# A change to a kernel

A Trainium2 kernel in raw Bass. Each change is traced through the code before it is run; then its result is given, and at the end why.

## The inputs

From the reference program:

~~~python
kernel_name = 'mk_gnn_preln_d4_gnn_r32_636da7'
~~~

The reference program's inputs, by name, type and shape:

~~~text
x: float32 [3125, 32]
src: int32 [100000]
dst: int32 [100000]
edge_attr_3: float32 [100000, 3]
edge_attr_32: float32 [100000, 32]
edge_weight: float32 [100000]
L0_gnn_u: float32 [1, 8]
L0_gnn_W1: float32 [128, 64]
L0_gnn_b1: float32 [128]
L0_gnn_gamma: float32 [128]
L0_gnn_beta: float32 [128]
L0_gnn_W2: float32 [32, 128]
L0_gnn_b2: float32 [32]
L1_gnn_w1: float32 [1, 64]
L1_gnn_b1: float32 [64]
L1_gnn_w2: float32 [64, 384]
L1_gnn_b2: float32 [384]
L3_gnn_gammas: float32 [3, 32]
L3_gnn_betas: float32 [3, 32]
~~~

## The kernel

This version passes the check below. Parts that the changes do not touch are left out, as marked.

~~~python
from contextlib import ExitStack
from math import sqrt
import concourse.bass as bass
from concourse import mybir
ALU = mybir.AluOpType
ACT = mybir.ActivationFunctionType
F32 = mybir.dt.float32
BF16 = mybir.dt.bfloat16
I32 = mybir.dt.int32
AX = mybir.AxisListType.X
P = 128
NODES, EDGES, FEAT = 3125, 100000, 32
NA = -(-NODES // P)
NP = NA * P
LAST = NODES - (NA - 1) * P
CH = -(-EDGES // (16 * P)) * 16
STEPS = CH // 4
PAIRS = CH // 2
PARTS = (2, 4)
HI = [-(-NA // n) for n in PARTS]
A_LO = 13
KEPT = 9
RING = NA - KEPT
HID0, HID1 = 128, 64
MSG = 34
ROW = 96
ZERO_PIECES = 20
BEHIND = 3
FULL = 28
TOGETHER = STEPS - BEHIND + 4 * FULL
EARLY = TOGETHER + 3 * (STEPS // 4 - FULL)
NCOL = [(n, min(512, NP - n)) for n in range(0, NP, 512)]
EPS = 1e-5
ALPHA = 0.9
BIG = NP * NP
def ds(start, size):
    if isinstance(start, int):
        return slice(start, start + size)
    return bass.ds(start, size)
def gnn_program(nc, x_in, src_in, dst_in, srcT_in, dstT_in, ea3_in, ea32_in, ew_in, ewT_in,
                w1T_in, b1_in, gamma_in, beta_in, w2T_in, b2_in, l1w1_in, l1b1_in, l1w2_in, l1b2_in,
                gam3_in, bet3_in, out):
    with ExitStack() as ctx:
        def sb(name, shape, dt=F32):
            return ctx.enter_context(nc.sbuf_tensor(name, shape, dt))
        def sem(name):
            return ctx.enter_context(nc.semaphore(name))
        adj_w = nc.dram_tensor("adj_w", [BIG + 2 * P, 1], F32, kind="Internal").ap()
        adj_c = nc.dram_tensor("adj_c", [BIG + 2 * P, 1], F32, kind="Internal").ap()
        keys_dram = nc.dram_tensor("keys_dram", [CH, P], F32, kind="Internal").ap()
        feat_dram = nc.dram_tensor("feat_dram", [NP, ROW], F32, kind="Internal").ap()
# ... lines 52 to 56 left out
        spare = sb("spare", [P, 2])
        ones_bf = sb("ones_bf", [P, 1], BF16)
        ones_f = sb("ones_f", [P, P])
        zero_bf = sb("zero_bf", [P, 512], BF16)
        valid = sb("valid", [P, NA])
        kept = sb("kept", [P, KEPT, NP])
        kept_all = kept[:, :, :].rearrange("p k n -> p (k n)")
        placed = [0]
        def edge(*dims, dt=F32, parts=P):
            n = 1
            for d in dims:
                n *= d
            words = n // 2 if dt == BF16 else n
            lo = placed[0]
            placed[0] += words
            assert placed[0] <= KEPT * NP
            v = kept_all[0:parts, lo:lo + words]
            if dt != F32:
                v = v.bitcast(dt)
            if len(dims) == 1:
                return v
            names = ["d%d" % i for i in range(len(dims))]
            return v.rearrange("p (%s) -> p %s" % (" ".join(names), " ".join(names)), **dict(zip(names, dims)))
        src_i = edge(CH, dt=I32)
# ... lines 81 to 90 left out
        sc_idx = edge(CH)
        sc_val = edge(PAIRS, 2, 2)
        add_to = sb("add_to", [P, 2, 2], I32)
        add_val = sb("add_val", [P, 2, 2, 2])
        count_to = sb("count_to", [P, 2], I32)
        count_val = sb("count_val", [P, 2])
        late_idx = sb("late_idx", [P, 2 * (PAIRS - EARLY)])
        late_val = sb("late_val", [P, PAIRS - EARLY, 2])
        pause = sb("pause", [1, 4])
        take_from = sb("take_from", [P, 2, 4], I32)
# ... lines 101 to 109 left out
        gath = edge(2, 4, ROW)
# ... lines 111 to 130 left out
        zn = sb("zn", [P, NA, FEAT])
# ... lines 132 to 136 left out
        fsum = sb("fsum", [P, 6, FEAT])
        bnst = sb("bnst", [P, len(NCOL), 6])
        bnagg = sb("bnagg", [P, 6])
        zring = sb("zring", [P, 8, FEAT])
        big = sb("big", [P, 4, NP])
        zeros = big[:, 0, :]
# ... lines 143 to 155 left out
        prod_all = prod[:, :, :, :].rearrange("p q k n -> p (q k n)")
        srcT = prod_all[0:112, 0:7 * P].bitcast(I32)
# ... lines 158 to 160 left out
        aggT = prod_all[:, 0:NP]
        ps = ctx.enter_context(nc.psum_tensor("ps", [P, 8, 512], F32))
# ... lines 163 to 165 left out
        s_zeroed = sem("adj_zeroed")
# ... lines 167 to 175 left out
        s_gath = [sem(f"gath{q}") for q in range(2)]
# ... lines 177 to 181 left out
        s_idx = sem("scatter_rows_ready")
        s_addto = sem("add_rows_placed")
        s_addval = sem("add_values_placed")
        s_cntto = sem("count_rows_placed")
        s_cntval = sem("count_values_placed")
        s_late = sem("late_counts_kept")
        s_take = sem("gather_rows_placed")
        s_aw = sem("adj_w_added")
        s_ac = sem("adj_c_added")
# ... lines 191 to 200 left out
        s_terms = sem("terms_ready")
# ... lines 202 to 217 left out
        s_z = sem("z_ready")
        s_zr = sem("zring_ready")
        s_blk = [sem(f"adj_block{q}") for q in range(4)]
        s_kept = sem("kept_blocks")
        s_mm = sem("block_used")
        s_aggc = sem("agg_copied")
        s_agga = sem("agg_copied_act")
        s_turn = sem("agg_turned")
        s_fs = sem("feature_sums")
        s_fsp = sem("feature_sums_in_psum")
        s_fin = sem("result_ready")
        s_out = sem("out_stored")
        def steps(eng, body):
            for s in range(2):
                body(s, s, 0)
            with eng.Fori(1, STEPS // 2 - 1) as t:
                for q in range(2):
                    body(t * 2 + q, q, t)
            for s in range(STEPS - 2, STEPS):
                body(s, s % 2, s // 2)
        def first(s, n=2):
            return isinstance(s, int) and s < n
        def is_last(s, n=1):
            return isinstance(s, int) and s >= STEPS - n
        def part_sums(n, part, width, rows=None):
            per_bank = PARTS[n] // 2
            c0 = part % per_bank * HI[n] * width
            return ps[:, part // per_bank, c0:c0 + (HI[n] if rows is None else rows) * width]
        block = ctx.enter_context(nc.Block())
        @block.sync
        def _(sp):
# ... lines 249 to 266 left out
            def load_keys(d, q):
                if not first(d):
                    sp.wait_ge(s_gap, 2 * (d - 1))
                row = keys_dram[ds(2 * d, 2), :].rearrange("(o c) p -> o (c p)", o=1)
                sp.dma_start(keyrow[:, q, :], row.broadcast_to([P, 2 * P])).then_inc(s_krow[q], 16)
            def load0(s, q, t):
                load_keys(s, q)
                if not first(s):
                    sp.wait_ge(s_prod[0], 4 * (s - 1))
                sp.dma_start(attr[:, q, :, :].rearrange("p k f -> p (k f)"),
                             ea32_in[:, ds(s * (4 * FEAT), 4 * FEAT)]).then_inc(s_attr[q], 16)
            steps(sp, load0)
            sp.wait_ge(s_table, 1)
            sp.dma_start(feat_dram.rearrange("(a b) r -> b a r", b=P), table).then_inc(s_feat, 16)
            def load1(s, q, t):
                load_keys(s + STEPS, q)
                if not first(s):
                    sp.wait_ge(s_hid, s - 1)
                row = ewT_in[ds(4 * s, 4), :].rearrange("(o c) p -> o (c p)", o=1)
                sp.dma_start(wrow[:, q, :], row.broadcast_to([HID1, 4 * P])).then_inc(s_wrow[q], 16)
            steps(sp, load1)
            sp.wait_ge(s_aw, 32 * PAIRS)
            sp.wait_ge(s_ac, 32 * EARLY)
            sp.wait_ge(s_late, 1)
            sp.wait_ge(s_feat, 16)
            sp.wait_ge(s_sum[1], CH)
            def load_round(r, adj):
                for i in range(RING):
                    if i >= 12:
                        sp.wait_ge(s_mm, r * NA + (i + KEPT - 3))
                    elif i >= 4 or not first(r, 1):
                        sp.wait_ge(s_mm, r * NA + (i - 3))
                    m = i if i < RING // 2 else i + KEPT
                    sp.dma_start(big[:, i % 4, :], adj[m * P:(m + 1) * P, :]).then_inc(s_blk[i % 4], 16)
            for layer, sums in enumerate((adj_w, adj_c)):
                adj = sums[0:BIG, :].rearrange("(s d) o -> s (d o)", d=NP)
                if layer == 1:
                    sp.wait_ge(s_ac, 32 * PAIRS)
                    sp.wait_ge(s_mm, 2 * NA + RING // 2 + KEPT)
                for c in range(KEPT):
                    m = RING // 2 + c
                    sp.dma_start(kept[:, c, :], adj[m * P:(m + 1) * P, :]).then_inc(s_kept, 16)
                load_round(3 * layer, adj)
                with sp.Fori(3 * layer + 1, 3 * layer + 3) as r:
                    load_round(r, adj)
# ... lines 312 to 317 left out
        def _(pool):
            pool.memset(zeros, 0.0).then_inc(s_zero, 1)
            pool.memset(ident[:, :], 0.0).then_inc(s_const, 1)
            pool.memset(earlier[:, :], 1.0).then_inc(s_const, 1)
# ... lines 322 to 329 left out
            pool.iota(iota_b[:, :], [[1, PARTS[1] * P]], base=0, channel_multiplier=0,
                      allow_small_or_imprecise_dtypes=True).then_inc(s_const, 1)
            pool.iota(iota_a[:, :], [[1, HI[0]]], base=0, channel_multiplier=0,
                      allow_small_or_imprecise_dtypes=True).then_inc(s_const, 1)
            pool.iota(spare[:, :], [[P, 2]], base=BIG, channel_multiplier=1,
                      allow_small_or_imprecise_dtypes=True).then_inc(s_const, 1)
            last_entry = pool.to_reg(BIG + 2 * P - 1)
            last_node = pool.to_reg(NP - 1)
            def snap(v):
                return v if isinstance(v, int) else pool.snap(v)
            def hold_for_waits(n):
                pool.tensor_tensor(pause[:, n:n + 1], spare[0:1, 0:1], spare[0:1, 1:2], ALU.add)
            def add_pair(d, q, kinds=(0, 1)):
                ready, landed = snap(d + 1), snap(d * 32)
                idx, val = sc_idx[:, ds(2 * d, 2)], sc_val[:, ds(d, 1), :, :].rearrange("p d v j -> p (d v) j")
                pool.wait_ge(s_idx, ready)
                pool.tensor_copy(add_to[:, q, :], idx).then_inc(s_addto, 1)
                pool.tensor_copy(add_val[:, q, :, :], val).then_inc(s_addval, 1)
                pool.wait_ge(s_addto, ready)
                pool.wait_ge(s_addval, ready)
                for v in kinds:
                    adj, done = ((adj_c, s_ac), (adj_w, s_aw))[v]
                    if not first(d, 1):
                        pool.wait_ge(done, landed)
                    hold_for_waits(v)
                    for j in range(2):
                        pool.indirect_dma_start(adj, bass.IndirectOffsetOnAxis(ap=add_to[:, q, j:j + 1], axis=0),
                                                add_val[:, q, v, j:j + 1], None, bounds_check=last_entry,
                                                compute_op=ALU.add).then_inc(done, 16)
            def add_counts(d, idx, val):
                n = d - TOGETHER
                placed, landed = snap(n + 1), snap(d * 32)
                pool.wait_ge(s_ac, landed)
                pool.tensor_copy(count_to[:, :], idx).then_inc(s_cntto, 1)
                pool.tensor_copy(count_val[:, :], val).then_inc(s_cntval, 1)
                pool.wait_ge(s_cntto, placed)
                pool.wait_ge(s_cntval, placed)
                hold_for_waits(3)
                for j in range(2):
                    pool.indirect_dma_start(adj_c, bass.IndirectOffsetOnAxis(ap=count_to[:, j:j + 1], axis=0),
                                            count_val[:, j:j + 1], None, bounds_check=last_entry,
                                            compute_op=ALU.add).then_inc(s_ac, 16)
            pool.wait_ge(s_zeroed, 16 * (2 * ZERO_PIECES + 2))
            add_pair(0, 0)
            with pool.Fori(0, (STEPS - BEHIND - 1) // 2) as t:
                add_pair(t * 2 + 1, 1)
                add_pair(t * 2 + 2, 0)
            pool.wait_ge(s_feat, 16)
            def gather(s, q):
                taken = snap(s + 1)
                if not first(s):
                    pool.wait_ge(s_terms, snap(2 * (s - 1)))
                pool.tensor_copy(take_from[:, q, :], src_i[:, ds(4 * s, 4)]).then_inc(s_take, 1)
                pool.wait_ge(s_take, taken)
                hold_for_waits(2)
                for k in range(4):
                    pool.indirect_dma_start(gath[:, q, k, :], None, feat_dram,
                                            bass.IndirectOffsetOnAxis(ap=take_from[:, q, k:k + 1], axis=0),
                                            bounds_check=last_node).then_inc(s_gath[q], 16)
            gather(0, 0)
            def four_steps(t, counts):
                for k in range(4):
                    s, q = t * 4 + k, k % 2
                    if not is_last(s):
                        gather(s + 1, 1 - q)
                    add_pair(s + (STEPS - BEHIND), 1 - q, (0, 1) if counts == 4 else (1,))
                    if k < counts < 4:
                        c = t * 3 + (STEPS - BEHIND + FULL + k)
                        add_counts(c, sc_idx[:, ds(2 * c, 2)],
                                   sc_val[:, ds(c, 1), 0, :].rearrange("p d j -> p (d j)"))
            four_steps(0, 4)
            with pool.Fori(1, FULL) as t:
                four_steps(t, 4)
            with pool.Fori(FULL, STEPS // 4 - 1) as t:
                four_steps(t, 3)
            four_steps(STEPS // 4 - 1, 3)
            for d in range(PAIRS - BEHIND, PAIRS):
                add_pair(d, d % 2, (1,))
            pool.wait_ge(s_late, 1)
            with pool.Fori(0, PAIRS - EARLY) as i:
                add_counts(i + EARLY, late_idx[:, ds(2 * i, 2)], late_val[:, ds(i, 1), :].rearrange("p d j -> p (d j)"))
        @block.scalar
        def _(act):
            act.wait_ge(s_zero, 1)
            act.wait_ge(s_keysd, 16)
            for adj in (adj_w, adj_c):
                act.dma_start(adj[BIG:BIG + 2 * P, :].rearrange("(p c) o -> p (c o)", p=P),
                              zeros[:, 0:2]).then_inc(s_zeroed, 16)
            def zero_piece(t, adj):
                act.dma_start(adj[ds(t * (BIG // ZERO_PIECES), BIG // ZERO_PIECES), :]
                              .rearrange("(p i c) o -> p i (c o)", p=P, i=2),
                              zeros[:, 0:BIG // ZERO_PIECES // P // 2].unsqueeze(1)
                              .broadcast_to([P, 2, BIG // ZERO_PIECES // P // 2])).then_inc(s_zeroed, 16)
            for t in range(2):
                for adj in (adj_w, adj_c):
                    zero_piece(t, adj)
            ln = [0]
            def std():
                ln[0] += 1
                act.wait_ge(s_var, ln[0])
                act.activation(st[:, 3, :], st[:, 2, :], ACT.Sqrt).then_inc(s_std, 1)
# ... lines 431 to 434 left out
            def compare(d, q):
                act.wait_ge(s_krow[q], d * 8 - q * 8 + 16)
                if not first(d, 1):
                    act.wait_ge(s_same, d)
                for i in range(2):
                    act.activation(key_gap[:, i, :], keyrow[:, q, :], ACT.Square, scale=-1.0,
                                   bias=key[:, ds(2 * d + i, 1)]).then_inc(s_gap, 1)
                act.wait_ge(s_gap, 2 * d + 2)
                if not first(d):
                    act.wait_ge(s_ded, d - 1)
                act.activation(same[:, q, :, :], key_gap[:, :, :], ACT.Relu, scale=-1.0,
                               bias=1.0).then_inc(s_same, 1)
            def onehots(n, s, q, bcol):
                wide = PARTS[n] * P
                if not first(s, 1):
                    act.wait_ge(s_oh[n], s)
                for k in range(4):
                    act.activation(dist2[:, k, 0:wide], iota_b[:, 0:wide], ACT.Square, scale=-1.0,
                                   bias=bcol[:, ds(4 * s + k, 1)]).then_inc(s_dist[n], 1)
                act.wait_ge(s_dist[n], 4 * (s + 1))
                if not first(s):
                    act.wait_ge(s_sum[n], 4 * (s - 1))
                act.activation(onehot[:, q, :, 0:wide], dist2[:, :, 0:wide], ACT.Relu, scale=-1.0,
                               bias=1.0).then_inc(s_oh[n], 1)
            act.wait_ge(s_edge, 1)
            def phase0(s, q, t):
                compare(s, q)
                onehots(0, s, q, b_src)
            for q in range(2):
                phase0(q, q, 0)
            with act.Fori(1, ZERO_PIECES - 1) as t:
                for q, adj in enumerate((adj_w, adj_c)):
                    zero_piece(t + 1, adj)
# ... lines 468 to 479 left out
            def phase1(s, q, t):
                compare(s + STEPS, q)
                act.wait_ge(s_wrow[q], 16 * (t + 1))
                if not first(s):
                    act.wait_ge(s_rad, 2 * (s - 1))
                act.activation(hidT[0:HID1, q, :], wrow[:, q, :], ACT.Relu, scale=l1w1[:, 0:1],
                               bias=l1b1[:, 0:1]).then_inc(s_hid, 1)
                if not first(s):
                    act.wait_ge(s_prod[1], 4 * (s - 1))
                act.activation(res[:, q, :, 40:41], wt[:, ds(4 * s, 4)].unsqueeze(2), ACT.Copy).then_inc(s_wcol, 1)
                onehots(1, s, q, b_dst)
            steps(act, phase1)
# ... lines 492 to 495 left out
            for r in range(6):
                act.wait_ge(s_z, r + 1)
                def copy_z(i, half):
                    if not first(i, 1):
                        act.wait_ge(s_mm, NA * r + 8 * i + 4 * half - 4)
                    act.activation(zring[:, 4 * half:4 * half + 4, :], zn[:, ds(8 * i + 4 * half, 4), :],
                                   ACT.Copy).then_inc(s_zr, 1)
                copy_z(0, 0)
                copy_z(0, 1)
                with act.Fori(1, NA // 8) as i:
                    copy_z(i, 0)
                    copy_z(i, 1)
                act.wait_ge(s_mm, NA * r + 20)
                act.activation(zring[:, 0:1, :], zn[:, NA - 1:NA, :], ACT.Copy).then_inc(s_zr, 1)
                act.wait_ge(s_mm, NA * (r + 1))
                for n in (1, 3, 5, 6):
                    c0, w = NCOL[n]
                    act.activation(aggT[:, c0:c0 + w], ps[:, n, 0:w], ACT.Copy).then_inc(s_agga, 1)
                if r == 2:
                    std()
                if r >= 3:
                    act.wait_ge(s_var, 4 + r)
                    act.activation(fsum[:, 3, :], fsum[:, 2, :], ACT.Sqrt).then_inc(s_std, 1)
        @block.tensor
        def _(pe):
            def open_banks(banks):
                for n in banks:
                    mm = pe.matmul(ps[:, n, :], zero_bf[:, 0:P], zero_bf[:, :], start=True, stop=True,
                                   skip_group_check=True)
                return mm
# ... lines 526 to 539 left out
            def scatter(n, s, q, k, width):
                pe.wait_ge(s_oh[n], s + 1)
                pe.wait_ge(s_prod[n], 4 * s + k + 1)
                for part in range(PARTS[n]):
                    mm = pe.matmul(part_sums(n, part, width), onehot[:, q, k, part * P:(part + 1) * P],
                                   prod[:, q, k, 0:HI[n] * width], start=False, stop=False, skip_group_check=True)
                mm.then_inc(s_sum[n], 1)
# ... lines 547 to 549 left out
            def phase0(s, q, t):
                merge(s, q)
                for k in range(4):
                    scatter(0, s, q, k, FEAT)
# ... lines 554 to 574 left out
            def radial(s, q, g):
                pe.wait_ge(s_hid, s + 1)
                if not first(s, 1):
                    pe.wait_ge(s_terms, 2 * s - 1 + g)
                for k in (2 * g, 2 * g + 1):
                    mm = pe.matmul(ps[:, 4 + k, 0:384], hidT[:, q, k * P:(k + 1) * P], w2mix[:, :],
                                   start=True, stop=True)
                mm.then_inc(s_rad, 1)
# ... lines 583 to 585 left out
            def phase1(s, q, t):
                merge(s + STEPS, q)
                if not is_last(s):
                    for g in range(2):
                        radial(s + 1, 1 - q, g)
                for k in range(4):
                    scatter(1, s, q, k, MSG)
            steps(pe, phase1)
            def spmm_round(r, norm):
                pe.wait_ge(s_z, r + 1)
                def block_times_z(m, values):
                    pe.wait_ge(s_zr, r * 7 + (m // 4 + 1))
                    g = 32 * (m % 4)
                    for n, (c0, w) in enumerate(NCOL):
                        mm = pe.matmul(ps[g:g + 32, n, 0:w], zring[:, m % 8, :], values[:, c0:c0 + w],
                                       start=(m < 4), stop=(m >= NA - 4), skip_group_check=True)
                    mm.then_inc(s_mm, 1)
                def ring_block(i):
                    m = i if i < RING // 2 else i + KEPT
                    pe.wait_ge(s_blk[i % 4], r * (RING // 4 * 16) + (i // 4 + 1) * 16)
                    block_times_z(m, big[:, i % 4, :])
                for i in range(RING // 2):
                    ring_block(i)
                pe.wait_ge(s_kept, 16 * KEPT * (2 if norm else 1))
                for c in range(KEPT):
                    block_times_z(RING // 2 + c, kept[:, c, :])
                for i in range(RING // 2, RING):
                    ring_block(i)
                for a in range(NA):
                    if a in (0, 8, 16):
                        pe.wait_ge(s_aggc, r * 3 + (a // 8 + 1))
                    if a in (4, 12, 20, 24):
                        pe.wait_ge(s_agga, r * 4 + {4: 1, 12: 2, 20: 3, 24: 4}[a])
                    bank, col = (7, a) if a < 16 else (0, a - 16)
                    mm = pe.matmul(ps[:, bank, col * FEAT:(col + 1) * FEAT], aggT[:, a * P:(a + 1) * P],
                                   stack_id[:, :], start=True, stop=True)
                mm.then_inc(s_turn, 1)
                if norm:
                    for i in range(2):
                        pe.wait_ge(s_fs, r * 2 - 6 + i + 1)
                        pe.matmul(ps[:, 1, i * FEAT:(i + 1) * FEAT], ones_f[:, :], fsum[:, 0, :],
                                  start=True, stop=True).then_inc(s_fsp, 1)
            with pe.Fori(0, 3) as r:
# ... lines 629 to 632 left out
        def _(dve):
            chain = [0]
            def link(ins):
                chain[0] += 1
                ins.then_inc(s_dve, 1)
                dve.wait_ge(s_dve, chain[0])
            def over_f(t):
                return t.unsqueeze(2).broadcast_to([P, NA, FEAT])
            def over_a(t):
                return t.unsqueeze(1).broadcast_to([P, NA, FEAT])
            V = nc.vector
            jobs = [0]
            def std():
                jobs[0] += 1
                dve.wait_ge(s_std, jobs[0])
            def layernorm():
                link(V.tensor_reduce(st[:, 0, :], x[:, :, :], AX, ALU.add))
                link(V.tensor_scalar(st[:, 1, :], st[:, 0, :], 1.0 / FEAT, None, ALU.mult))
                link(V.tensor_tensor(cen[:, :, :], x[:, :, :], over_f(st[:, 1, :]), ALU.subtract))
                link(V.tensor_tensor(sq[:, :, :], cen[:, :, :], cen[:, :, :], ALU.mult))
                link(V.tensor_reduce(st[:, 0, :], sq[:, :, :], AX, ALU.add))
                V.tensor_scalar(st[:, 2, :], st[:, 0, :], 1.0 / FEAT, EPS, ALU.mult, ALU.add).then_inc(s_var, 1)
                std()
                link(V.reciprocal(st[:, 1, :], st[:, 3, :]))
                link(V.tensor_tensor(sq[:, :, :], cen[:, :, :], over_f(st[:, 1, :]), ALU.mult))
                link(V.tensor_scalar(h[:, :, :], sq[:, :, :], 0.0, None, ALU.max))
# ... lines 659 to 702 left out
            def mark_earlier(d, q):
                dve.wait_ge(s_same, d + 1)
                if not first(d):
                    dve.wait_ge(s_ded, d - 1)
                within = same[:, q, :, :].rearrange("p i (j e) -> p (i j) e", j=2)[:, 0:4:3, :]
                V.tensor_tensor(same_tri[:, q, :, :], within, earlier[:, :].unsqueeze(1).broadcast_to([P, 2, P]),
                                ALU.mult).then_inc(s_tri, 1)
            def entries(d, q):
                dve.wait_ge(s_ded, d + 1)
                if not first(d, 1):
                    dve.wait_ge(s_idx, d)
                m = ps[:, 2 + q, 0:14].rearrange("p (j v) -> p j v", j=2)
                V.tensor_reduce(sc_val[:, ds(d, 1), :, :].rearrange("p d v j -> p (d j) v"),
                                m[:, :, 1:7].rearrange("p j (v i) -> p j v i", i=3), AX, ALU.add)
                V.scalar_tensor_tensor(out=offs[:, :], in0=m[:, :, 0], scalar=0.0, in1=to_spare[:, ds(2 * d, 2)],
                                       op0=ALU.is_gt, op1=ALU.mult).then_inc(s_offs, 1)
            def entry_places(d):
                dve.wait_ge(s_offs, d + 1)
                V.tensor_tensor(sc_idx[:, ds(2 * d, 2)], offs[:, :], key[:, ds(2 * d, 2)],
                                ALU.add).then_inc(s_idx, 1)
            def products(n, s, q, k, acol, rows, width):
                if not first(s):
                    dve.wait_ge(s_sum[n], 4 * s - 8 + k + 1)
                V.scalar_tensor_tensor(
                    out=prod[:, q, k, 0:HI[n] * width].rearrange("p (a m) -> p a m", a=HI[n]),
                    in0=iota_a[:, 0:HI[n]].unsqueeze(2).broadcast_to([P, HI[n], width]),
                    scalar=acol[:, ds(4 * s + k, 1)], in1=rows.unsqueeze(1).broadcast_to([P, HI[n], width]),
                    op0=ALU.is_equal, op1=ALU.mult).then_inc(s_prod[n], 1)
            def phase0(s, q, t):
                mark_earlier(s, q)
                dve.wait_ge(s_attr[q], 16 * (t + 1))
                for k in range(4):
                    products(0, s, q, k, a_src, attr[:, q, k, :], FEAT)
                    if k == 2:
                        entries(s, q)
                entry_places(s)
# ... lines 739 to 765 left out
            Q = w2mix[:, 0:256].rearrange("h (o x) -> h o x", o=16)
            AB = w2mix[:, 256:384].rearrange("h (u x) -> h u x", u=8)
# ... lines 768 to 781 left out
            dve.wait_ge(s_zeroed, 16 * (2 * ZERO_PIECES + 2))
# ... lines 783 to 787 left out
            def phase1(s, q, t):
                dve.wait_ge(s_gath[q], 64 * (t + 1))
                F = gath[:, q, :, :].rearrange("p k (t c) -> p k t c", c=16)
                r3 = rdir[:, ds(4 * s, 4), :]
# ... lines 792 to 803 left out
                for g in range(2):
                    dve.wait_ge(s_rad, 2 * s + g + 1)
                    T = terms[:, g, :, :]
# ... lines 807 to 836 left out
            dve.wait_ge(s_idx, PAIRS)
            V.tensor_copy(late_idx[:, :], sc_idx[:, 2 * EARLY:2 * PAIRS])
            V.tensor_copy(late_val[:, :, :], sc_val[:, EARLY:PAIRS, 0, :]).then_inc(s_late, 1)
# ... lines 840 to 848 left out
            V.tensor_scalar(dinv[:, 0, :], deg[:, :, 0], 1.2e-35, None, ALU.max)
            V.tensor_scalar(dinv[:, 1, :], deg[:, :, 1], 1.0, None, ALU.add).then_inc(s_var, 1)
            std()
            link(V.reciprocal(dinv[:, :, :], dinv[:, :, :]))
# ... lines 853 to 855 left out
            turned = ((0, 16, 7), (16, NA, 0))
            def part(a0, a1, bank):
                return ps[:, bank, 0:(a1 - a0) * FEAT].rearrange("p (a f) -> p a f", f=FEAT)
            def copy_sums(r):
                dve.wait_ge(s_mm, NA * (r + 1))
                for n in (0, 2, 4):
                    V.tensor_copy(aggT[:, n * 512:(n + 1) * 512], ps[:, n, :]).then_inc(s_aggc, 1)
                dve.wait_ge(s_turn, r + 1)
            V.tensor_tensor(zn[:, :, :], h[:, :, :], over_f(dinv[:, 0, :]), ALU.mult).then_inc(s_z, 1)
            link(V.tensor_scalar(cen[:, :, :], h[:, :, :], 1.0 - ALPHA, None, ALU.mult))
            for r in range(3):
# ... lines 867 to 874 left out
                if r < 2:
                    V.tensor_tensor(zn[:, :, :], h[:, :, :], over_f(dinv[:, 0, :]), ALU.mult).then_inc(s_z, 1)
            link(V.tensor_tensor(x[:, :, :], x[:, :, :], h[:, :, :], ALU.add))
            layernorm()
            V.tensor_tensor(zn[:, :, :], h[:, :, :], over_f(dinv[:, 1, :]), ALU.mult).then_inc(s_z, 1)
            def over_nodes(i, r, src):
                V.tensor_reduce(fsum[:, 0, :], src.rearrange("p a f -> p f a"), AX, ALU.add).then_inc(s_fs, 1)
                dve.wait_ge(s_fsp, 2 * (r - 3) + i + 1)
                return ps[:, 1, i * FEAT:(i + 1) * FEAT]
# ... lines 884 to 904 left out
_INS = [("x", (NP, FEAT)), ("src", (P, CH)), ("dst", (P, CH)), ("srcT", (112, 7 * P)), ("dstT", (112, 7 * P)),
# ... lines 906 to 909 left out
def kernel(**inputs):
# ... lines 911 to 914 left out
    def padded(a, rows, fill):
        return _np.concatenate([a, _np.full((rows - a.shape[0],) + a.shape[1:], fill, a.dtype)])
# ... lines 917 to 931 left out
    for name, shape in _INS:
        a = _np.ascontiguousarray(data[name].reshape(shape))
        arrays[f"in_{name}"] = a
        args.append(nc.dram_tensor(f"in_{name}", shape, mybir.dt.from_np(a.dtype), kind="ExternalInput").ap())
    args.append(nc.dram_tensor("out_0", (NODES, FEAT), F32, kind="ExternalOutput").ap())
# ... lines 937 to 940 left out
~~~

## The check

Each version is built for the chip and then run in the instruction-level simulator with its race detector on. The run must end, and the outputs must be finite and agree with the reference within bounds. A version can fail by a data race, a semaphore race, a deadlock, NaN or inf, wrong values, a read of memory that it has not written, or a refusal by the build. The simulator fills memory that was never written with NaN and refuses most reads of bytes that still belong to an earlier tile.

## Change 1, to the kernel above

~~~diff
--- before.py
+++ after.py
@@ -25,10 +25,10 @@
 MSG = 34
 ROW = 96
 ZERO_PIECES = 20
+HALF = NP // 2
+FIRST = 150
 BEHIND = 3
-FULL = 28
-TOGETHER = STEPS - BEHIND + 4 * FULL
-EARLY = TOGETHER + 3 * (STEPS // 4 - FULL)
+ORDER0 = [*range(RING // 2), *range(RING // 2 + KEPT, NA), *range(RING // 2, RING // 2 + KEPT)]
 NCOL = [(n, min(512, NP - n)) for n in range(0, NP, 512)]
 EPS = 1e-5
 ALPHA = 0.9
@@ -45,8 +45,9 @@
             return ctx.enter_context(nc.sbuf_tensor(name, shape, dt))
         def sem(name):
             return ctx.enter_context(nc.semaphore(name))
-        adj_w = nc.dram_tensor("adj_w", [BIG + 2 * P, 1], F32, kind="Internal").ap()
-        adj_c = nc.dram_tensor("adj_c", [BIG + 2 * P, 1], F32, kind="Internal").ap()
+        both = nc.dram_tensor("both", [BIG + 2 * P, 2], F32, kind="Internal").ap()
+        adj_w = nc.dram_tensor("adj_w", [NP, NP], F32, kind="Internal").ap()
+        adj_c = nc.dram_tensor("adj_c", [NP, NP], F32, kind="Internal").ap()
         keys_dram = nc.dram_tensor("keys_dram", [CH, P], F32, kind="Internal").ap()
         feat_dram = nc.dram_tensor("feat_dram", [NP, ROW], F32, kind="Internal").ap()
         ident = sb("ident", [P, P])
@@ -88,16 +89,8 @@
         wt = edge(CH)
         wparts = edge(CH, 7, dt=BF16)
         rdir = edge(CH, 5)
-        sc_idx = edge(CH)
+        sc_idx = edge(CH, dt=I32)
         sc_val = edge(PAIRS, 2, 2)
-        add_to = sb("add_to", [P, 2, 2], I32)
-        add_val = sb("add_val", [P, 2, 2, 2])
-        count_to = sb("count_to", [P, 2], I32)
-        count_val = sb("count_val", [P, 2])
-        late_idx = sb("late_idx", [P, 2 * (PAIRS - EARLY)])
-        late_val = sb("late_val", [P, PAIRS - EARLY, 2])
-        pause = sb("pause", [1, 4])
-        take_from = sb("take_from", [P, 2, 4], I32)
         keyrow = edge(2, 2 * P)
         key_gap = edge(2, 2 * P)
         same = edge(2, 2, 2 * P, dt=BF16)
@@ -154,6 +147,8 @@
         tmp_i = big[:, 3, 0:CH].bitcast(I32)
         wrest = big[:, 3, CH:2 * CH]
         prod_all = prod[:, :, :, :].rearrange("p q k n -> p (q k n)")
+        stage_c = prod_all[:, 0:2 * HALF].rearrange("p (t n) -> p t n", t=2)
+        stage_w = kept[:, KEPT - 1, :].rearrange("p (t n) -> p t n", t=2)
         srcT = prod_all[0:112, 0:7 * P].bitcast(I32)
         dstT = prod_all[0:112, 7 * P:14 * P].bitcast(I32)
         keyT = prod_all[0:112, 14 * P:21 * P]
@@ -180,14 +175,7 @@
         s_ded = sem("merged_ready")
         s_offs = sem("offs_ready")
         s_idx = sem("scatter_rows_ready")
-        s_addto = sem("add_rows_placed")
-        s_addval = sem("add_values_placed")
-        s_cntto = sem("count_rows_placed")
-        s_cntval = sem("count_values_placed")
-        s_late = sem("late_counts_kept")
-        s_take = sem("gather_rows_placed")
-        s_aw = sem("adj_w_added")
-        s_ac = sem("adj_c_added")
+        s_add = sem("entries_added")
         s_dist = [sem(f"p{n}_dist_ready") for n in range(2)]
         s_oh = [sem(f"p{n}_onehot_ready") for n in range(2)]
         s_prod = [sem(f"p{n}_prod_ready") for n in range(2)]
@@ -220,6 +208,12 @@
         s_blk = [sem(f"adj_block{q}") for q in range(4)]
         s_kept = sem("kept_blocks")
         s_mm = sem("block_used")
+        s_half = sem("first_half_used")
+        s_ld = [sem(f"half{q}_loaded") for q in range(4)]
+        s_wcp = sem("w_half_copied")
+        s_ccp = sem("c_half_copied")
+        s_wout = [sem(f"w_half{q}_stored") for q in range(2)]
+        s_cout = [sem(f"c_half{q}_stored") for q in range(2)]
         s_aggc = sem("agg_copied")
         s_agga = sem("agg_copied_act")
         s_turn = sem("agg_turned")
@@ -285,30 +279,42 @@
                 row = ewT_in[ds(4 * s, 4), :].rearrange("(o c) p -> o (c p)", o=1)
                 sp.dma_start(wrow[:, q, :], row.broadcast_to([HID1, 4 * P])).then_inc(s_wrow[q], 16)
             steps(sp, load1)
-            sp.wait_ge(s_aw, 32 * PAIRS)
-            sp.wait_ge(s_ac, 32 * EARLY)
-            sp.wait_ge(s_late, 1)
+            sp.wait_ge(s_add, 32 * PAIRS)
             sp.wait_ge(s_feat, 16)
             sp.wait_ge(s_sum[1], CH)
+            pairs_of = both[0:BIG, :].rearrange("(s d) o -> s (d o)", d=NP)
+            for j in range(2 * NA):
+                i, half = j // 2, j % 2
+                m = ORDER0[i]
+                if j >= 4:
+                    sp.wait_ge(s_mm if half else s_half, i - 1)
+                    sp.wait_ge(s_wcp, j - 3)
+                    sp.wait_ge(s_ccp, j - 3)
+                sp.dma_start(big[:, j % 4, :],
+                             pairs_of[m * P:(m + 1) * P, half * NP:(half + 1) * NP]).then_inc(s_ld[j % 4], 16)
+            sp.wait_ge(s_mm, NA)
+            sp.wait_ge(s_wcp, 2 * NA)
+            sp.wait_ge(s_ccp, 2 * NA)
+            for t in range(2):
+                sp.wait_ge(s_wout[t], 16 * RING)
             def load_round(r, adj):
                 for i in range(RING):
                     if i >= 12:
                         sp.wait_ge(s_mm, r * NA + (i + KEPT - 3))
-                    elif i >= 4 or not first(r, 1):
+                    elif i >= 4 or not first(r):
                         sp.wait_ge(s_mm, r * NA + (i - 3))
                     m = i if i < RING // 2 else i + KEPT
                     sp.dma_start(big[:, i % 4, :], adj[m * P:(m + 1) * P, :]).then_inc(s_blk[i % 4], 16)
-            for layer, sums in enumerate((adj_w, adj_c)):
-                adj = sums[0:BIG, :].rearrange("(s d) o -> s (d o)", d=NP)
-                if layer == 1:
-                    sp.wait_ge(s_ac, 32 * PAIRS)
-                    sp.wait_ge(s_mm, 2 * NA + RING // 2 + KEPT)
-                for c in range(KEPT):
-                    m = RING // 2 + c
-                    sp.dma_start(kept[:, c, :], adj[m * P:(m + 1) * P, :]).then_inc(s_kept, 16)
-                load_round(3 * layer, adj)
-                with sp.Fori(3 * layer + 1, 3 * layer + 3) as r:
-                    load_round(r, adj)
+            load_round(1, adj_w)
+            load_round(2, adj_w)
+            for t in range(2):
+                sp.wait_ge(s_cout[t], 16 * NA)
+            sp.wait_ge(s_mm, 2 * NA + RING // 2 + KEPT)
+            for c in range(KEPT):
+                m = RING // 2 + c
+                sp.dma_start(kept[:, c, :], adj_c[m * P:(m + 1) * P, :]).then_inc(s_kept, 16)
+            with sp.Fori(3, 6) as r:
+                load_round(r, adj_c)
             sp.wait_ge(s_fin, 1)
             sp.dma_start(out[0:(NA - 1) * P, :].rearrange("(a b) f -> b a f", b=P),
                          x[:, 0:NA - 1, :]).then_inc(s_out, 16)
@@ -335,94 +341,52 @@
                       allow_small_or_imprecise_dtypes=True).then_inc(s_const, 1)
             last_entry = pool.to_reg(BIG + 2 * P - 1)
             last_node = pool.to_reg(NP - 1)
-            def snap(v):
-                return v if isinstance(v, int) else pool.snap(v)
-            def hold_for_waits(n):
-                pool.tensor_tensor(pause[:, n:n + 1], spare[0:1, 0:1], spare[0:1, 1:2], ALU.add)
-            def add_pair(d, q, kinds=(0, 1)):
-                ready, landed = snap(d + 1), snap(d * 32)
-                idx, val = sc_idx[:, ds(2 * d, 2)], sc_val[:, ds(d, 1), :, :].rearrange("p d v j -> p (d v) j")
-                pool.wait_ge(s_idx, ready)
-                pool.tensor_copy(add_to[:, q, :], idx).then_inc(s_addto, 1)
-                pool.tensor_copy(add_val[:, q, :, :], val).then_inc(s_addval, 1)
-                pool.wait_ge(s_addto, ready)
-                pool.wait_ge(s_addval, ready)
-                for v in kinds:
-                    adj, done = ((adj_c, s_ac), (adj_w, s_aw))[v]
-                    if not first(d, 1):
-                        pool.wait_ge(done, landed)
-                    hold_for_waits(v)
-                    for j in range(2):
-                        pool.indirect_dma_start(adj, bass.IndirectOffsetOnAxis(ap=add_to[:, q, j:j + 1], axis=0),
-                                                add_val[:, q, v, j:j + 1], None, bounds_check=last_entry,
-                                                compute_op=ALU.add).then_inc(done, 16)
-            def add_counts(d, idx, val):
-                n = d - TOGETHER
-                placed, landed = snap(n + 1), snap(d * 32)
-                pool.wait_ge(s_ac, landed)
-                pool.tensor_copy(count_to[:, :], idx).then_inc(s_cntto, 1)
-                pool.tensor_copy(count_val[:, :], val).then_inc(s_cntval, 1)
-                pool.wait_ge(s_cntto, placed)
-                pool.wait_ge(s_cntval, placed)
-                hold_for_waits(3)
+            def add_pair(d):
+                pool.wait_ge(s_idx, d + 1)
+                if d:
+                    pool.wait_ge(s_add, 32 * d)
                 for j in range(2):
-                    pool.indirect_dma_start(adj_c, bass.IndirectOffsetOnAxis(ap=count_to[:, j:j + 1], axis=0),
-                                            count_val[:, j:j + 1], None, bounds_check=last_entry,
-                                            compute_op=ALU.add).then_inc(s_ac, 16)
-            pool.wait_ge(s_zeroed, 16 * (2 * ZERO_PIECES + 2))
-            add_pair(0, 0)
-            with pool.Fori(0, (STEPS - BEHIND - 1) // 2) as t:
-                add_pair(t * 2 + 1, 1)
-                add_pair(t * 2 + 2, 0)
+                    pool.indirect_dma_start(both,
+                                            bass.IndirectOffsetOnAxis(ap=sc_idx[:, 2 * d + j:2 * d + j + 1], axis=0),
+                                            sc_val[:, d, j, :], None, bounds_check=last_entry,
+                                            compute_op=ALU.add).then_inc(s_add, 16)
+            def gather(s, ks):
+                if s >= 2:
+                    pool.wait_ge(s_terms, 2 * (s - 1))
+                for k in ks:
+                    pool.indirect_dma_start(gath[:, s % 2, k, :], None, feat_dram,
+                                            bass.IndirectOffsetOnAxis(ap=src_i[:, 4 * s + k:4 * s + k + 1], axis=0),
+                                            bounds_check=last_node).then_inc(s_gath[s % 2], 16)
+            pool.wait_ge(s_zeroed, 16 * (2 * ZERO_PIECES + 1))
+            for d in range(FIRST):
+                add_pair(d)
             pool.wait_ge(s_feat, 16)
-            def gather(s, q):
-                taken = snap(s + 1)
-                if not first(s):
-                    pool.wait_ge(s_terms, snap(2 * (s - 1)))
-                pool.tensor_copy(take_from[:, q, :], src_i[:, ds(4 * s, 4)]).then_inc(s_take, 1)
-                pool.wait_ge(s_take, taken)
-                hold_for_waits(2)
-                for k in range(4):
-                    pool.indirect_dma_start(gath[:, q, k, :], None, feat_dram,
-                                            bass.IndirectOffsetOnAxis(ap=take_from[:, q, k:k + 1], axis=0),
-                                            bounds_check=last_node).then_inc(s_gath[q], 16)
-            gather(0, 0)
-            def four_steps(t, counts):
-                for k in range(4):
-                    s, q = t * 4 + k, k % 2
-                    if not is_last(s):
-                        gather(s + 1, 1 - q)
-                    add_pair(s + (STEPS - BEHIND), 1 - q, (0, 1) if counts == 4 else (1,))
-                    if k < counts < 4:
-                        c = t * 3 + (STEPS - BEHIND + FULL + k)
-                        add_counts(c, sc_idx[:, ds(2 * c, 2)],
-                                   sc_val[:, ds(c, 1), 0, :].rearrange("p d j -> p (d j)"))
-            four_steps(0, 4)
-            with pool.Fori(1, FULL) as t:
-                four_steps(t, 4)
-            with pool.Fori(FULL, STEPS // 4 - 1) as t:
-                four_steps(t, 3)
-            four_steps(STEPS // 4 - 1, 3)
-            for d in range(PAIRS - BEHIND, PAIRS):
-                add_pair(d, d % 2, (1,))
-            pool.wait_ge(s_late, 1)
-            with pool.Fori(0, PAIRS - EARLY) as i:
-                add_counts(i + EARLY, late_idx[:, ds(2 * i, 2)], late_val[:, ds(i, 1), :].rearrange("p d j -> p (d j)"))
+            gather(0, range(4))
+            added = FIRST
+            for s in range(STEPS):
+                for g in range(2):
+                    if s + 1 < STEPS:
+                        gather(s + 1, (2 * g, 2 * g + 1))
+                    if added < min(PAIRS, s + STEPS + 1 - BEHIND):
+                        add_pair(added)
+                        added += 1
+            for d in range(added, PAIRS):
+                add_pair(d)
         @block.scalar
         def _(act):
             act.wait_ge(s_zero, 1)
             act.wait_ge(s_keysd, 16)
-            for adj in (adj_w, adj_c):
-                act.dma_start(adj[BIG:BIG + 2 * P, :].rearrange("(p c) o -> p (c o)", p=P),
-                              zeros[:, 0:2]).then_inc(s_zeroed, 16)
-            def zero_piece(t, adj):
-                act.dma_start(adj[ds(t * (BIG // ZERO_PIECES), BIG // ZERO_PIECES), :]
+            act.dma_start(both[BIG:BIG + 2 * P, :].rearrange("(p c) o -> p (c o)", p=P),
+                          zeros[:, 0:4]).then_inc(s_zeroed, 16)
+            def zero_piece(t, half):
+                lo = half * (BIG // 2)
+                act.dma_start(both[ds(t * (BIG // ZERO_PIECES // 2) + lo, BIG // ZERO_PIECES // 2), :]
                               .rearrange("(p i c) o -> p i (c o)", p=P, i=2),
                               zeros[:, 0:BIG // ZERO_PIECES // P // 2].unsqueeze(1)
                               .broadcast_to([P, 2, BIG // ZERO_PIECES // P // 2])).then_inc(s_zeroed, 16)
             for t in range(2):
-                for adj in (adj_w, adj_c):
-                    zero_piece(t, adj)
+                for half in range(2):
+                    zero_piece(t, half)
             ln = [0]
             def std():
                 ln[0] += 1
@@ -463,8 +427,8 @@
             for q in range(2):
                 phase0(q, q, 0)
             with act.Fori(1, ZERO_PIECES - 1) as t:
-                for q, adj in enumerate((adj_w, adj_c)):
-                    zero_piece(t + 1, adj)
+                for q in range(2):
+                    zero_piece(t + 1, q)
                     phase0(t * 2 + q, q, t)
             with act.Fori(ZERO_PIECES - 1, STEPS // 2) as t:
                 for q in range(2):
@@ -493,7 +457,46 @@
             ln[0] += 1
             act.wait_ge(s_var, ln[0])
             act.activation(dinv[:, :, :], dinv[:, :, :], ACT.Sqrt).then_inc(s_std, 1)
-            for r in range(6):
+            def group_z(g):
+                act.activation(zring[:, 4 * (g % 2):4 * (g % 2) + 4, :], zn[:, ORDER0[4 * g]:ORDER0[4 * g] + 4, :],
+                               ACT.Copy).then_inc(s_zr, 1)
+            act.wait_ge(s_z, 1)
+            group_z(0)
+            group_z(1)
+            for j in range(2 * NA):
+                i, half, t = j // 2, j % 2, j % 2
+                m = ORDER0[i]
+                act.wait_ge(s_ld[j % 4], 16 * (j // 4 + 1))
+                if i < RING and j >= 2:
+                    act.wait_ge(s_wout[t], 16 * (j // 2))
+                w_to = stage_w[:, t, :] if i < RING else kept[:, i - RING, half * HALF:(half + 1) * HALF]
+                if i == NA - 1:
+                    act.wait_ge(s_wout[t], 16 * RING)
+                act.activation(w_to, big[:, j % 4, :].rearrange("p (n o) -> p n o", o=2)[:, :, 1],
+                               ACT.Copy).then_inc(s_wcp, 1)
+                if i < RING:
+                    act.wait_ge(s_wcp, j + 1)
+                    act.dma_start(adj_w[m * P:(m + 1) * P, half * HALF:(half + 1) * HALF],
+                                  stage_w[:, t, :]).then_inc(s_wout[t], 16)
+                act.wait_ge(s_ccp, j + 1)
+                act.dma_start(adj_c[m * P:(m + 1) * P, half * HALF:(half + 1) * HALF],
+                              stage_c[:, t, :]).then_inc(s_cout[t], 16)
+                if half and i % 4 == 3:
+                    act.wait_ge(s_mm, i + 1)
+                    if i < 15:
+                        group_z(i // 4 + 2)
+                    elif i == 15:
+                        act.activation(zring[:, 0:1, :], zn[:, ORDER0[NA - 1]:ORDER0[NA - 1] + 1, :],
+                                       ACT.Copy).then_inc(s_zr, 1)
+            def copy_sums(r):
+                act.wait_ge(s_mm, NA * (r + 1))
+                for n in (1, 3, 5, 6):
+                    c0, w = NCOL[n]
+                    act.activation(aggT[:, c0:c0 + w], ps[:, n, 0:w], ACT.Copy).then_inc(s_agga, 1)
+            for t in range(2):
+                act.wait_ge(s_cout[t], 16 * NA)
+            copy_sums(0)
+            for r in range(1, 6):
                 act.wait_ge(s_z, r + 1)
                 def copy_z(i, half):
                     if not first(i, 1):
@@ -507,10 +510,7 @@
                     copy_z(i, 1)
                 act.wait_ge(s_mm, NA * r + 20)
                 act.activation(zring[:, 0:1, :], zn[:, NA - 1:NA, :], ACT.Copy).then_inc(s_zr, 1)
-                act.wait_ge(s_mm, NA * (r + 1))
-                for n in (1, 3, 5, 6):
-                    c0, w = NCOL[n]
-                    act.activation(aggT[:, c0:c0 + w], ps[:, n, 0:w], ACT.Copy).then_inc(s_agga, 1)
+                copy_sums(r)
                 if r == 2:
                     std()
                 if r >= 3:
@@ -602,15 +602,25 @@
                     mm.then_inc(s_mm, 1)
                 def ring_block(i):
                     m = i if i < RING // 2 else i + KEPT
-                    pe.wait_ge(s_blk[i % 4], r * (RING // 4 * 16) + (i // 4 + 1) * 16)
+                    pe.wait_ge(s_blk[i % 4], (r - 1) * (RING // 4 * 16) + (i // 4 + 1) * 16)
                     block_times_z(m, big[:, i % 4, :])
                 for i in range(RING // 2):
                     ring_block(i)
-                pe.wait_ge(s_kept, 16 * KEPT * (2 if norm else 1))
+                if norm:
+                    pe.wait_ge(s_kept, 16 * KEPT)
+                else:
+                    pe.wait_ge(s_wcp, 2 * NA)
                 for c in range(KEPT):
                     block_times_z(RING // 2 + c, kept[:, c, :])
                 for i in range(RING // 2, RING):
                     ring_block(i)
+                turn(r)
+                if norm:
+                    for i in range(2):
+                        pe.wait_ge(s_fs, r * 2 - 6 + i + 1)
+                        pe.matmul(ps[:, 1, i * FEAT:(i + 1) * FEAT], ones_f[:, :], fsum[:, 0, :],
+                                  start=True, stop=True).then_inc(s_fsp, 1)
+            def turn(r):
                 for a in range(NA):
                     if a in (0, 8, 16):
                         pe.wait_ge(s_aggc, r * 3 + (a // 8 + 1))
@@ -620,12 +630,22 @@
                     mm = pe.matmul(ps[:, bank, col * FEAT:(col + 1) * FEAT], aggT[:, a * P:(a + 1) * P],
                                    stack_id[:, :], start=True, stop=True)
                 mm.then_inc(s_turn, 1)
-                if norm:
-                    for i in range(2):
-                        pe.wait_ge(s_fs, r * 2 - 6 + i + 1)
-                        pe.matmul(ps[:, 1, i * FEAT:(i + 1) * FEAT], ones_f[:, :], fsum[:, 0, :],
-                                  start=True, stop=True).then_inc(s_fsp, 1)
-            with pe.Fori(0, 3) as r:
+            pieces = ([(0, 512, 0, 0), (512, 512, 1, 0), (1024, 512, 2, 0), (1536, 64, 3, 0)],
+                      [(0, 448, 3, 64), (448, 512, 4, 0), (960, 512, 5, 0), (1472, 128, 6, 0)])
+            pe.wait_ge(s_z, 1)
+            for j in range(2 * NA):
+                i, half = j // 2, j % 2
+                pe.wait_ge(s_zr, i // 4 + 1)
+                pe.wait_ge(s_ld[j % 4], 16 * (j // 4 + 1))
+                g = 32 * (i % 4)
+                values = big[:, j % 4, :].rearrange("p (n o) -> p n o", o=2)
+                for c0, w, bank, col in pieces[half]:
+                    mm = pe.matmul(ps[g:g + 32, bank, col:col + w], zring[:, i % 8, :], values[:, c0:c0 + w, 1],
+                                   start=(i < 4 and (bank != 3 or not half)), stop=(i >= NA - 4),
+                                   skip_group_check=True)
+                mm.then_inc(s_mm if half else s_half, 1)
+            turn(0)
+            with pe.Fori(1, 3) as r:
                 spmm_round(r, False)
             with pe.Fori(3, 6) as r:
                 spmm_round(r, True)
@@ -712,7 +732,7 @@
                 if not first(d, 1):
                     dve.wait_ge(s_idx, d)
                 m = ps[:, 2 + q, 0:14].rearrange("p (j v) -> p j v", j=2)
-                V.tensor_reduce(sc_val[:, ds(d, 1), :, :].rearrange("p d v j -> p (d j) v"),
+                V.tensor_reduce(sc_val[:, ds(d, 1), :, :].rearrange("p d j v -> p (d j) v"),
                                 m[:, :, 1:7].rearrange("p j (v i) -> p j v i", i=3), AX, ALU.add)
                 V.scalar_tensor_tensor(out=offs[:, :], in0=m[:, :, 0], scalar=0.0, in1=to_spare[:, ds(2 * d, 2)],
                                        op0=ALU.is_gt, op1=ALU.mult).then_inc(s_offs, 1)
@@ -779,7 +799,7 @@
                                       ps[:, bank, 0:(a1 - a0) * 32].rearrange("p (a f) -> p a f", f=32), ALU.add)
             link(ins)
             layernorm()
-            dve.wait_ge(s_zeroed, 16 * (2 * ZERO_PIECES + 2))
+            dve.wait_ge(s_zeroed, 16 * (2 * ZERO_PIECES + 1))
             rows = table.rearrange("p a (t c) -> p a t c", c=16)
             comps = h[:, :, 8:32].rearrange("p a (v i) -> p a i v", i=3)
             V.tensor_copy(rows[:, :, 0, 0:8], h[:, :, 0:8])
@@ -834,9 +854,6 @@
                 for k in range(4):
                     products(1, s, q, k, a_dst, res[:, q, k, 8:42], MSG)
             steps(dve, phase1)
-            dve.wait_ge(s_idx, PAIRS)
-            V.tensor_copy(late_idx[:, :], sc_idx[:, 2 * EARLY:2 * PAIRS])
-            V.tensor_copy(late_val[:, :, :], sc_val[:, EARLY:PAIRS, 0, :]).then_inc(s_late, 1)
             dve.wait_ge(s_sum[1], CH)
             for part in range(PARTS[1]):
                 rows = len(range(part, NA, PARTS[1]))
@@ -863,6 +880,15 @@
                 dve.wait_ge(s_turn, r + 1)
             V.tensor_tensor(zn[:, :, :], h[:, :, :], over_f(dinv[:, 0, :]), ALU.mult).then_inc(s_z, 1)
             link(V.tensor_scalar(cen[:, :, :], h[:, :, :], 1.0 - ALPHA, None, ALU.mult))
+            for j in range(2 * NA):
+                t = j % 2
+                dve.wait_ge(s_ld[j % 4], 16 * (j // 4 + 1))
+                if j >= 2:
+                    dve.wait_ge(s_cout[t], 16 * (j // 2))
+                V.tensor_copy(stage_c[:, t, :],
+                              big[:, j % 4, :].rearrange("p (n o) -> p n o", o=2)[:, :, 0]).then_inc(s_ccp, 1)
+            for t in range(2):
+                dve.wait_ge(s_cout[t], 16 * NA)
             for r in range(3):
                 copy_sums(r)
                 for a0, a1, bank in turned:
~~~

### Trace

1. The diff in order.
- Constants: `HALF`=1600, `FIRST`=150 and `ORDER0` are new; `FULL`, `TOGETHER` and `EARLY` go. NA=25, NP=3200, RING=16, KEPT=9, STEPS=196, PAIRS=392, BIG=10,240,000.
- DRAM: `both` [BIG+256, 2] takes the sums; `adj_w` and `adj_c` become [NP, NP].
- SBUF: `sc_idx` becomes I32, and the staging tiles and `pause` go. `stage_c` lies over `prod_all[:, 0:3200]`, `stage_w` over `kept[:, 8]`.
- Semaphores: `s_add`, `s_half`, `s_ld`, `s_wcp`, `s_ccp`, `s_wout`, `s_cout` are new.
- SP: 50 half-block loads into `big`, then rounds 1 to 5.
- Pool: unrolled scatters and gathers reading `sc_idx` and `src_i` directly.
- ACT: zeroing of `both`, a split loop for round 0 that also fills `zring`, then rounds 1 to 5.
- PE: round 0 in `pieces`, `turn` split out, `s_blk` rebased.
- DVE: `sc_val` layout, zeroed count, late copies gone, a c-split loop.

2. Zeroing. A piece is 256,000 rows of 2, which is 128 x 2 x 2000 elements, and the source slice is `zeros[:, 0:2000]`. Twenty pieces per half cover 5,120,000 rows, which is BIG/2. Issued: 1 spare piece, 4 before the loop, and 18 x 2 in `Fori(1, 19)` with `t + 1` from 2 to 19. That is 41, matching `16 * (2 * ZERO_PIECES + 1)`. Closed.

3. Scatter. `sc_val` is (d, j, v), and the reduce writes `"p d j v -> p (d j) v"`, so `sc_val[:, d, j, :]` is the pair (count, weight). The old kinds gave v=0 to `adj_c` and v=1 to `adj_w`, so column 0 of `both` is c and column 1 is w. Indices stay below 2^24, so the Vector engine's fp32 arithmetic gives exact integers into the I32 output. Each pair waits for `32 * d`, the full count of every earlier scatter. The Trainium skill's DMA page requires that completion wait between accumulates on the same bytes. Closed.

4. Can the Pool order starve the gathers? `gather(s + 1, ...)` needs `s_terms` at 2s. The adds run from 150 by two per step, limited by `added < s + 194`. The largest d in step s is s+193, needing `s_idx` at s+194, reached by phase-1 step s-3 (196 + s - 3 + 1). That step does not depend on gather s+1. The loop covers the remaining pairs and the tail finishes at 391. Closed.

5. The `big` ring in round 0. Load j=4 (i=2, half 0) waits for `s_half` 1, `s_wcp` 1 and `s_ccp` 1: all three readers of load 0. Load j=5 waits for `s_mm` 1. Load j=32 waits for `s_half` 15, `s_wcp` 29 and `s_ccp` 29. Load j=49 waits for `s_mm` 23 and copies at 46. Each covers j-4. `s_ld[j % 4]` at `16 * (j // 4 + 1)` is met by all of that slot's loads so far, since the next load of the slot is held behind its readers. Closed.

6. Staging. `stage_w` half t is rewritten at j after `s_wout[t]` reaches `16 * (j // 2)`, so j=2 waits for 16 and j=31 for 240. For i=24 the target `kept[:, 8, half*HALF...]` is the same bytes as `stage_w[:, half]`, and `s_wout[t] >= 16 * RING` comes before the write. `stage_c` shares `aggT`; ACT and DVE both wait for `s_cout[t]` at 400 before their sum copies. Closed.

7. PSUM pieces. Half 0 fills columns 0 to 1599 and ends in bank 3 columns 0 to 63; half 1 begins at bank 3 column 64 with start off. Does it add onto stale data? The PSUM page of the Trainium skill states that a first matmul clears the bits over the whole bank in the written quadrants. Half 0 of the same i clears bank 3 for quadrant g, so half 1 overwrites. The four i<4 use four different quadrants. Closed.

8. `zring` in round 0. PE requires `pe.wait_ge(s_zr, i // 4 + 1)` and reads `zring[:, i % 8, :]`. Seven fills are needed: groups 0 to 5 (i = 0 to 23), then one block for i=24. `ORDER0` is 0–7, 17–24, 8–16, so each group of four is contiguous. ACT fills groups 0 and 1 first. The later fills run at `half and i % 4 == 3`:
- i=3: `s_mm` 4, group 2 into slots 0–3; `s_zr` 3.
- i=7: `s_mm` 8, group 3 into slots 4–7; `s_zr` 4.
- i=11: `s_mm` 12, group 4 into slots 0–3; `s_zr` 5.
- i=15: `if i < 15` is false, so `elif i == 15` writes `zring[:, 0:1, :]` from block 16; `s_zr` 6.
- i=19 and i=23: only the `s_mm` wait.

Group 5 is never copied, and the final block goes in one group too early.

9. Does anything order the i=15 write against the reader of slot 0? Group 4 belongs to i=16 to 19, and i=16 reads slot 0 in j=32 and j=33. ACT's write waits for `s_mm` 16, meaning only i=0 to 15 are used. PE before j=32 waits for `s_zr` 5, which the group-4 copy already met, and for `s_ld[0]` at 144. That load needs only `s_half` 15, `s_wcp` 29 and `s_ccp` 29, none of which waits for ACT's j=31 work. So neither access waits for the other: ACT overwrites `zring[:, 0]` while PE may read it as its stationary operand. The wait for `s_zr` 6 comes only at i=20, too late. This is a data race on SBUF, independent of values.

10. What follows later. At i=20 to 23 PE passes with `s_zr` 6 and would read group 3's blocks from slots 4–7 as group 5. At i=24 it waits for `s_zr` 7. ACT has made six increments and reaches `copy_sums(0)`, which waits for `s_mm` 25, so neither proceeds. A hang on every schedule would follow if the race did not stop the run.

11. Remaining places. In rounds 1 and 2, `s_blk` is rebased by `(r - 1)` and SP waits for `s_mm` NA, all w and c copies, and both `s_wout` before reloading; those counts agree. The c kept load waits for both `s_cout` and the last use of kept in round 2. `pe.wait_ge(s_wcp, 2 * NA)` covers the kept blocks. `kernel`, `merge` and phase1 are partly left out; nothing in the finding rests on them.

12. Weighing. The unordered slot-0 write and read at i=15/16 come first; the missing seventh `s_zr` increment blocks PE at i=24, eight blocks later. The race detector is on, and the conflicting accesses have no ordering edge, so the race is expected to be reported before the hang. The hang is the close alternative, should the detector not flag that pair.

Verdict before the run: it fails with a data race (chance of passing: 2 in 100).

### Result

The version failed with a data race.

~~~text
RaceCondition: Single-core race (core 0)
WRITE(zring) without proper synchronization with prior op READ(zring) which is PE instruction #8037, but this WRITE is only synchronized with PE instructions through #8029.
Prior Instruction I-5302 :  PE Matmult out=[dt.float32@ps_set+3072:[[4096, 32], [1, 128]]] in=[dt.float32@big_set+6145:[[12800, 128], [2, 128]], dt.float32@zring_set:[[256, 128], [1, 32]]] start_tensor_calc=False stop_tensor_calc=False tile_size=(128, 32) tile_position=(0, 0)  update:S[block_used]++1
Current Instruction I-4146 : ACT Activation wait:S[block_used]>=16 out=[dt.float32@zring_set:[[256, 128], [1, 32]]] in=[dt.float32@zn_set+512:[[800, 128], [1, 32]], 0, 1, 0] func=ActivationFunctionType.Copy  update:S[zring_ready]++1
~~~

## Trying a fix

Steps 8 and 9 found this fault. The WRITE is the `elif i == 15` copy from zn_set+512, block 16, synchronized through PE #8029 by block_used>=16. READ #8037, at big_set+6145 and ps_set+3072, is the last piece of j=33. Both limits must be 19.

~~~diff
--- before.py
+++ after.py
@@ -484,7 +484,7 @@
                 if half and i % 4 == 3:
                     act.wait_ge(s_mm, i + 1)
-                    if i < 15:
+                    if i < 19:
                         group_z(i // 4 + 2)
-                    elif i == 15:
+                    elif i == 19:
                         act.activation(zring[:, 0:1, :], zn[:, ORDER0[NA - 1]:ORDER0[NA - 1] + 1, :],
                                        ACT.Copy).then_inc(s_zr, 1)
~~~

At i=15 group 5 fills slots 4 to 7, whose last readers are covered by `s_mm` 16. At i=19 the single block fills slot 0 after `s_mm` 20, past its reader i=16. The fills now make seven `s_zr` increments, as i=24 and the `r * 7` waits of later rounds need. The remaining risk is a fault hidden after j=33, in the kept copies or rounds 1 to 5; their printed counts agree. Chance of passing: 90 in 100.

The patched version passed the check.

The pass confirms the seven fills and the order of the slot-0 write in the simulator; the patched version was not run on a chip. The patch cures the fault and keeps the whole change, with no printed second place to mend. "Both limits must be 19" is too strong: as `i % 4 == 3` holds, `i < 16` selects the same passes as `i < 19`, and by the code the single block could also wait until i=23.

## Why change 1 failed

The rule that decides the case is in the message: a write must be ordered after the earlier reads of its bytes. Before the change, `act.wait_ge(s_mm, NA * r + 20)` stood in front of the single-block copy in every round, and `copy_z` made six fills before it.

A run on the chip would go wrong too: the Trainium skill's overview page calls unsynced concurrent access to the same memory a real hazard, and the code starves PE at i=24.

The trace in hindsight. The verdict's forecast of a data race was right. Steps 8 and 9 decided it and hold. Step 4 leans on phase 1's `s_idx` increments, which lie in left-out lines. Step 10's hang at i=24 agrees with the code, but no run shows it because the race stopped the run first. The pass of the patched version, which leaves the zeroing, PSUM pieces and staging as they were, supports the closings of steps 2, 6 and 7 in the simulator only.

To carry over. When a loop refills a two-group ring behind a consumer, list each refill with its slot, its trigger count and the first and last reader, then check that each trigger comes no earlier than the last reader of the slot's old contents, and that the fills reach every count the consumer waits for, in this round and in later ones.
